# A change to a kernel

A Trainium2 kernel in Tile. Each change is traced through the code before it is run; then its result is given, and at the end why.

## The inputs

From the reference program:

~~~python
kernel_name = 'mk_adj_resnorm_d2_adj_128_ddecc1'
def setup_inputs(seed: int = 0):
    np.random.seed(seed)
    _w = jnp.asarray
    def _rec_inputs():
        import jax
        import jax.numpy as jnp
        _gk = jax.random.key(seed)
        x = -0.0005207 + 1.001 * jax.random.normal(jax.random.fold_in(_gk, 1), (3327, 128), jnp.float32)
        _a = jax.random.bernoulli(jax.random.fold_in(_gk, 2), 0.00120228, (3327, 3327))
        _a = jnp.logical_or(_a, jnp.eye(3327, dtype=bool))
        _af = _a.astype(jnp.float32)
        _af = _af * jax.random.uniform(jax.random.fold_in(_gk, 3), (3327, 3327), jnp.float32, 0.05, 1)
        adj = _af
        return x, adj
    x, adj = _rec_inputs()
    def _L0_gnn_setup():
        import jax, jax.numpy as jnp
        import numpy as np
        N = 16384
        IN_DIM = 128
        OUT_DIM = 128
        def _message(X, A, W):
            deg = jnp.sum(A, axis=1, keepdims=True)
            A_norm = A / jnp.where(deg > 0, deg, 1.0)
            return A_norm @ X @ W
        key = jax.random.key(seed)
        k1, k2, k3, k4 = jax.random.split(key, 4)
        X = jax.random.normal(k1, (N, IN_DIM), dtype=jnp.float32)
        A = jax.random.uniform(k2, (N, N), dtype=jnp.float32)
        W_in = jax.random.normal(k3, (IN_DIM, OUT_DIM), dtype=jnp.float32) / np.sqrt(IN_DIM)
        W_out = jax.random.normal(k4, (IN_DIM, OUT_DIM), dtype=jnp.float32) / np.sqrt(IN_DIM)
        return {'X': X, 'A': A, 'W_in': W_in, 'W_out': W_out}
    _L0_gnn_all = _L0_gnn_setup()
    _L0_gnn_in = {k: v for k, v in _L0_gnn_all.items() if k in ('W_in', 'W_out', )}
    del _L0_gnn_all
    def _L1_gnn_setup():
        import jax, jax.numpy as jnp
        import numpy as np
        N = 1024
        D = 128
        H = 8
        key = jax.random.key(seed)
        ks = jax.random.split(key, 7)
        s = (D * H) ** (-0.5)
        return {'x': jax.random.normal(ks[0], (N, D), dtype=jnp.float32), 'spatial_encoding': jax.random.normal(ks[1], (N, N), dtype=jnp.float32), 'edge_encoding': jax.random.normal(ks[2], (N, N), dtype=jnp.float32), 'Wq': jax.random.normal(ks[3], (D * H, D), dtype=jnp.float32) * s, 'Wk': jax.random.normal(ks[4], (D * H, D), dtype=jnp.float32) * s, 'Wv': jax.random.normal(ks[5], (D * H, D), dtype=jnp.float32) * s, 'Wo': jax.random.normal(ks[6], (D, D * H), dtype=jnp.float32) * s}
    _L1_gnn_all = _L1_gnn_setup()
    _L1_gnn_in = {k: v for k, v in _L1_gnn_all.items() if k in ('Wq', 'Wk', 'Wv', 'Wo', )}
    del _L1_gnn_all
    return {
        "x": x,
        "adj": adj,
        "L0_gnn_W_in": _L0_gnn_in["W_in"],
        "L0_gnn_W_out": _L0_gnn_in["W_out"],
        "L1_gnn_Wq": _L1_gnn_in["Wq"],
        "L1_gnn_Wk": _L1_gnn_in["Wk"],
        "L1_gnn_Wv": _L1_gnn_in["Wv"],
        "L1_gnn_Wo": _L1_gnn_in["Wo"],
    }
~~~

## The kernel

This version passes the check below. Parts that the changes do not touch are left out, as marked.

~~~python
from contextlib import ExitStack
import concourse.bass as bass
import concourse.tile as tile
from concourse import mybir
from concourse._compat import with_exitstack
from concourse.bass import ds
from concourse.masks import make_identity
F32 = mybir.dt.float32
BF16 = mybir.dt.bfloat16
U32 = mybir.dt.uint32
I32 = mybir.dt.int32
AF = mybir.ActivationFunctionType
ALU = mybir.AluOpType
AX = mybir.AxisListType
ENG = mybir.EngineType
PSUM = bass.MemoryType.PSUM
DRAM = bass.MemoryType.DRAM
P = 128
N = 3327
NT = 26
NP = NT * P
D = 128
H = 8
HEADS = D
G = NP * D
NB = 512
BLOCKS = [(n0, min(NB, N - n0)) for n0 in range(0, N, NB)]
GH = 4
NG = HEADS // GH
PARTS = 3
QROWS = [0, 0, 0, 1, 1, 2]
KROWS = [(0, 3), (3, 2), (5, 1)]
KR = 8 * len(QROWS)
VW = H + 1
CW = 10
SLOTS = 16
EPS = 1e-5
LOWEST = -3.0e38
MW = 1024
THIRD = N // 3
STRIPE = 26
PACE = 4
LEAD = 34
def bank_cuts(width):
    return [(c, min(NB, width - c)) for c in range(0, width, NB)]
@with_exitstack
def gnn_layers(ctx: ExitStack, tc: tile.TileContext, x, adj, adjt, w_in, w_out, wq, wk, wv, wo, out):
    nc = tc.nc
    const = ctx.enter_context(tc.tile_pool(name="const", bufs=1))
    dram = ctx.enter_context(tc.tile_pool(name="dram", bufs=1, space=DRAM))
    ident = const.tile([P, P], F32, name="ident")
    make_identity(nc, ident)
    eps = const.tile([P, 1], F32, name="eps")
    nc.vector.memset(eps, EPS)
    x1 = const.tile([P, NT, D], F32, name="x1")
    near = const.tile([P, NT, SLOTS], U32, name="near")
    weight = const.tile([P, NT, SLOTS], F32, name="weight")
    gain = const.tile([P, NT, SLOTS], F32, name="gain")
    bad = const.tile([1, 1], I32, name="bad")
    q_d = dram.tile([PARTS * H, G + N], BF16, name="q_d")
    k_d = dram.tile([PARTS * H, G], BF16, name="k_d")
    v_d = dram.tile([G, VW], F32, name="v_d")
    qf_d = dram.tile([G, H], F32, name="qf_d")
    kf_d = dram.tile([G, H], F32, name="kf_d")
    kn_d = dram.tile([N, HEADS * H], F32, name="kn_d")
    vn_d = dram.tile([N, HEADS * H], F32, name="vn_d")
    ones_d = dram.tile([2, NP], BF16, name="ones_d")
    negmax_d = dram.tile([NG * len(BLOCKS), 2, GH * NB], BF16, name="negmax_d")
    flatmax_d = dram.tile([2, G], BF16, name="flatmax_d")
    o_d = dram.tile([H + 1, G], F32, name="o_d")
    near_d = dram.tile([G, CW], F32, name="near_d")
    def layernorm(rows, stats, small, dst):
        nt = rows.shape[1]
        for t in range(nt):
            st = small.tile([P, nc.vector.BN_STATS_DIM], F32, name="st")
            nc.vector.bn_stats(st, rows[:, t, :])
            nc.vector.bn_aggr(stats[:, t, :], st)
        std = small.tile([P, nt], F32, name="std")
        nc.scalar.activation(std, stats[:, :, 1], AF.Sqrt, bias=eps)
        rstd = small.tile([P, nt], F32, name="rstd")
        nc.vector.reciprocal(rstd, std)
        for t in range(nt):
            nc.vector.tensor_scalar(
                dst(t), rows[:, t, :], stats[:, t, 0:1], rstd[:, t : t + 1], op0=ALU.subtract, op1=ALU.mult
            )
    with ExitStack() as c0:
        keep = c0.enter_context(tc.tile_pool(name="keep", bufs=1))
        x0 = keep.tile([P, NT, D], F32, name="x0")
        nc.sync.dma_start(x0, x.rearrange("(t p) d -> p t d", p=P))
        ws = {}
        for name, w, width in (("w_in", w_in, D), ("w_out", w_out, D), ("wq", wq, H * D), ("wk", wk, H * D), ("wv", wv, H * D)):
            ws[name] = keep.tile([P, width], F32, name=name)
            nc.gpsimd.dma_start(ws[name], w)
        x1t = keep.tile([P, NP], F32, name="x1t")
        with ExitStack() as c1:
            big = c1.enter_context(tc.tile_pool(name="big", bufs=1))
            rows = c1.enter_context(tc.tile_pool(name="rows", bufs=6))
            small = c1.enter_context(tc.tile_pool(name="small", bufs=2))
            unread = big.tile([P, N], BF16, name="unread")
            count = big.tile([P, NT], F32, name="count")
            below = big.tile([P, NT], F32, name="below")
            top_w = big.tile([P, NT, 3 * 8], F32, name="top_w")
            top_at = big.tile([P, NT, 3 * 8], U32, name="top_at")
            slot = big.tile([P, NT, SLOTS], U32, name="slot")
            recip, yt = {}, {}
            with tc.tile_pool(name="ps_acc", bufs=1, space=PSUM) as ps_acc:
                for name, a, other in (("out", adj, "in"), ("in", adjt, "out")):
                    acc = ps_acc.tile([P, len(BLOCKS), NB], F32, name="acc")
                    deg = big.tile([P, NT], F32, name=f"deg_{other}")
                    for t in range(NT):
                        a_t = rows.tile([P, N], F32, name="a_t")
                        (nc.sync, nc.scalar)[t % 2].dma_start(a_t, a[t * P : (t + 1) * P, :])
                        nc.scalar.activation(unread, a_t, AF.Copy, accum_out=deg[:, t : t + 1])
                        for b, (n0, w) in enumerate(BLOCKS):
                            nc.tensor.matmul(acc[:, b, :w], x0[:, t, :], a_t[:, n0 : n0 + w], start=t == 0, stop=t == NT - 1)
                        if name == "in":
                            nc.scalar.activation(unread, a_t, AF.Relu, scale=-1.0, accum_out=below[:, t : t + 1])
                            continue
                        nc.scalar.activation(unread, a_t, AF.Sign, accum_out=count[:, t : t + 1])
                        for c in range(3):
# ... lines 121 to 125 left out
                        rest = small.tile([P, 3 * 8], F32, name="rest")
# ... lines 127 to 129 left out
                    yt[name] = big.tile([P, NP], F32, name=f"yt_{name}")
# ... lines 131 to 133 left out
                    pos = big.tile([P, NT], F32, name=f"pos_{other}")
                    nc.vector.scalar_tensor_tensor(pos, deg, 0.0, deg, op0=ALU.is_gt, op1=ALU.mult)
                    recip[other] = big.tile([P, NT], F32, name=f"recip_{other}")
                    nc.vector.scalar_tensor_tensor(recip[other], deg, 0.0, pos, op0=ALU.is_le, op1=ALU.add)
                    nc.vector.reciprocal(recip[other], recip[other])
            where = big.tile([P, NT, SLOTS], F32, name="where")
            slot_f = big.tile([P, NT, SLOTS], F32, name="slot_f")
            nc.vector.tensor_copy(slot_f, slot)
            at_f = big.tile([P, NT, 3 * 8], F32, name="at_f")
# ... lines 143 to 145 left out
            place = big.tile([P, 3 * 8], F32, name="place")
            for c in range(3 * 8):
                nc.gpsimd.memset(place[:, c : c + 1], float(c))
            for t0 in range(0, NT, 2):
                these = slice(t0, t0 + 2)
                shape = [P, 2, SLOTS, 3 * 8]
                hit = small.tile(shape, F32, name="hit")
# ... lines 153 to 159 left out
                nc.vector.tensor_reduce(where[:, these, :], hit, axis=AX.X, op=ALU.add)
            nc.vector.tensor_scalar(where, where, float(N - 1), None, op0=ALU.min)
            nc.vector.tensor_copy(near, where)
            with tc.tile_pool(name="ps_mix", bufs=2, space=PSUM) as ps_mix:
                for t in range(NT):
                    for name in ("in", "out"):
                        mix = ps_mix.tile([P, D], F32, name=f"mix_{name}")
                        nc.tensor.matmul(mix, yt[name][:, t * P : (t + 1) * P], ws[f"w_{name}"], start=True, stop=True)
                        nc.vector.scalar_tensor_tensor(
                            x0[:, t, :], mix, recip[name][:, t : t + 1], x0[:, t, :], op0=ALU.mult, op1=ALU.add
                        )
                stats = big.tile([P, NT, 2], F32, name="stats")
                layernorm(x0, stats, small, lambda t: x1[:, t, :])
                for t0 in range(0, NT, 4):
                    tr = ps_mix.tile([P, 4, P], F32, name="tr")
                    n = min(4, NT - t0)
                    for t in range(n):
                        nc.tensor.transpose(tr[:, t, :], x1[:, t0 + t, :], ident)
                    nc.scalar.copy(x1t[:, t0 * P : (t0 + n) * P], tr[:, :n, :])
                over = small.tile([P, NT], F32, name="over")
                used = small.tile([P, NT, SLOTS], F32, name="used")
                nc.vector.tensor_scalar(used, weight, 0.0, None, op0=ALU.is_gt)
                nc.vector.tensor_reduce(over, used, axis=AX.X, op=ALU.add)
                nc.vector.tensor_tensor(over, over, count, op=ALU.not_equal)
                nc.vector.tensor_add(over, over, below)
                nc.vector.tensor_tensor(used[:, :, 1:], where[:, :, 1:], where[:, :, : SLOTS - 1], op=ALU.is_equal)
                nc.vector.tensor_mul(used[:, :, 1:], used[:, :, 1:], weight[:, :, 1:])
                twice = small.tile([P, NT], F32, name="twice")
                nc.vector.tensor_reduce(twice, used[:, :, 1:], axis=AX.X, op=ALU.max)
                nc.vector.tensor_add(over, over, twice)
                most = small.tile([P, 1], F32, name="most")
                nc.vector.reduce_max(most, over, axis=AX.X)
                mark = small.tile([P, 1], F32, name="mark")
                nc.vector.tensor_scalar(mark, most, 0.0, None, op0=ALU.is_gt)
                ones = small.tile([P, 1], F32, name="ones")
                nc.vector.memset(ones, 1.0)
                marks = ps_mix.tile([1, 1], F32, name="marks", bufs=1)
                nc.tensor.matmul(marks, mark, ones, start=True, stop=True)
                nc.vector.tensor_copy(bad, marks)
        with ExitStack() as c1:
            stage = c1.enter_context(tc.tile_pool(name="stage", bufs=2))
            vbuf = c1.enter_context(tc.tile_pool(name="vbuf", bufs=1))
            ps_pr = c1.enter_context(tc.tile_pool(name="ps_pr", bufs=4, space=PSUM))
            ones = vbuf.tile([2, NP], BF16, name="ones")
            nc.gpsimd.memset(ones, 1.0)
            nc.gpsimd.dma_start(ones_d, ones)
            nc.gpsimd.dma_start(flatmax_d[:, HEADS * N :], ones[:, : G - HEADS * N])
            zeros = vbuf.tile([1, G - HEADS * N, CW], F32, name="zeros")
            nc.gpsimd.memset(zeros, 0.0)
            nc.gpsimd.dma_start(near_d[HEADS * N :, :].rearrange("(o g) w -> o g w", o=1), zeros)
            nc.gpsimd.dma_start(
                o_d[:, HEADS * N :].rearrange("(o h) g -> o h g", o=1),
                zeros.rearrange("p g w -> p (g w)")[:, : (H + 1) * (G - HEADS * N)].rearrange("p (h g) -> p h g", h=H + 1),
            )
            v_sb = [vbuf.tile([P, D, VW], F32, name=f"v_sb{i}") for i in range(2)]
            for v in v_sb:
                nc.gpsimd.memset(v, 1.0)
            for t in range(NT):
                g = slice(t * P * D, (t + 1) * P * D)
                for name in ("wq", "wk", "wv"):
                    pr = ps_pr.tile([P, H * D], F32, name="pr")
                    for c, w in bank_cuts(H * D):
                        nc.tensor.matmul(pr[:, c : c + w], x1t[:, t * P : (t + 1) * P], ws[name][:, c : c + w], start=True, stop=True)
                    if name == "wv":
                        v = v_sb[t % 2]
                        nc.vector.tensor_copy(v[:, :, :H], pr.rearrange("p (c h) -> p c h", h=H))
                        nc.gpsimd.dma_start(v_d[g, :].rearrange("(p c) w -> p c w", p=P), v)
                        continue
                    full = stage.tile([P, H, D], F32, name=f"{name}_full")
                    nc.scalar.mul(full.rearrange("p h c -> p (h c)"), pr, 0.5 * D**-0.5 if name == "wq" else 1.0)
                    flat = stage.tile([P, D, H], F32, name=f"{name}_flat")
                    nc.gpsimd.tensor_copy(flat, full.rearrange("p h c -> p c h"))
                    nc.sync.dma_start((qf_d if name == "wq" else kf_d)[g, :].rearrange("(p c) h -> p c h", p=P), flat)
                    sb = stage.tile([P, PARTS, H, D], BF16, name=f"{name}_sb")
                    left = stage.tile([P, H, D], F32, name=f"{name}_left")
                    nc.scalar.copy(sb[:, 0], full)
                    nc.vector.tensor_sub(left, full, sb[:, 0])
                    nc.scalar.copy(sb[:, 1], left)
                    nc.vector.tensor_sub(sb[:, 2], left, sb[:, 1])
                    nc.sync.dma_start(
                        (q_d if name == "wq" else k_d)[:, g].rearrange("r (p c) -> p r c", p=P),
                        sb.rearrange("p a h c -> p (a h) c"),
                    )
            nc.scalar.activation(gain, weight, AF.Exp, scale=-2.0)
            nc.vector.tensor_scalar(gain, gain, -1.0, 1.0, op0=ALU.mult, op1=ALU.add)
    with ExitStack() as c1:
        fixed = c1.enter_context(tc.tile_pool(name="fixed", bufs=1))
        load = c1.enter_context(tc.tile_pool(name="load", bufs=2))
        work = c1.enter_context(tc.tile_pool(name="work", bufs=2))
        probs = c1.enter_context(tc.tile_pool(name="probs", bufs=16))
        side = c1.enter_context(tc.tile_pool(name="side", bufs=1))
        ps_e = c1.enter_context(tc.tile_pool(name="ps_e", bufs=3, space=PSUM))
        ps_m = c1.enter_context(tc.tile_pool(name="ps_m", bufs=2, space=PSUM))
        ps_o = c1.enter_context(tc.tile_pool(name="ps_o", bufs=1, space=PSUM))
        k_st = [fixed.tile([P, GH, NP], BF16, name=f"k_st{i}") for i in range(2)]
        for k in k_st:
            for j in range(GH):
                nc.sync.dma_start(k[KR : KR + 2, j, :], ones_d)
        def load_group(g):
            k = k_st[g % 2]
            heads = k_d[:, g * GH * N : g * GH * N + GH * N]
            for base in (0, 64):
                for slot, parts in KROWS:
                    r = base + H * slot
                    nc.sync.dma_start(
                        k[r : r + H * parts, :, :N], heads[: H * parts].rearrange("r (j n) -> r j n", j=GH)
                    )
            v4 = load.tile([P, GH, NT, VW], F32, name="v4")
            for j in range(GH):
                at = (g * GH + j) * N
                nc.sync.dma_start(v4[:, j, :, :], v_d[at : at + NP, :].rearrange("(p t) w -> p t w", t=NT))
            return k, v4
        def load_queries(g, b):
            n0, w = BLOCKS[b]
            wp = -(-w // P) * P
            q = load.tile([P, GH, NB], BF16, name="q_st", bufs=5)
            at = g * GH * N + n0
            for base in (0, 64):
                for slot, part in enumerate(QROWS):
                    r = base + H * slot
                    src = q_d[part * H : (part + 1) * H, at : at + GH * N].rearrange("h (j n) -> h j n", j=GH)
                    nc.sync.dma_start(q[r : r + H, :, :wp], src[:, :, :wp])
            return q
        groups, queries = {}, {}
        def group_of(g):
            if g not in groups:
                groups[g] = load_group(g)
            return groups[g]
        def queries_of(g, b):
            if (g, b) not in queries:
                queries[g, b] = load_queries(g, b)
            return queries[g, b]
        def maxima():
            for g in range(NG):
                for b, (n0, w) in enumerate(BLOCKS):
                    ntl = -(-w // P)
                    k, _ = group_of(g)
                    q = queries_of(g, b)
                    if b == 3 and g + 1 < NG:
                        group_of(g + 1)
                    if b + 1 < len(BLOCKS) or g + 1 < NG:
                        queries_of(g + (b + 1) // len(BLOCKS), (b + 1) % len(BLOCKS))
                    mx = work.tile([P, NB // P, GH, 4], F32, name="mx")
                    for i in range(ntl):
                        for j in range(GH):
                            for c in range(3):
                                yield (k, q, i, [(j, c * MW), (j, c * MW + NB)], NB, mx[:, i, j, c : c + 1])
                        yield (k, q, i, [(j, 3 * MW) for j in range(GH)], N - 3 * MW, mx[:, i, :, 3])
                    nm = work.tile([P, GH, NB // P], F32, name="nm")
                    nc.vector.tensor_reduce(
                        nm[:, :, :ntl], mx[:, :ntl].rearrange("p i j c -> p j i c"), axis=AX.X, op=ALU.max, negate=True
                    )
                    two = work.tile([P, 2, GH, NB // P], BF16, name="two")
                    if ntl < NB // P:
                        nc.vector.memset(two, 0.0)
                    nc.vector.tensor_copy(two[:, 0, :, :ntl], nm[:, :, :ntl])
                    nc.vector.tensor_sub(two[:, 1, :, :ntl], nm[:, :, :ntl], two[:, 0, :, :ntl])
                    turned = work.tile([P, 32], BF16, name="turned")
                    nc.vector.transpose(turned, two.rearrange("p a j i -> p (a j i)"))
                    chunk = negmax_d[g * len(BLOCKS) + b]
                    for s in range(4):
                        nc.sync.dma_start(
                            chunk.rearrange("a (j i s n) -> s (a j i) n", j=GH, s=4, n=32)[s],
                            turned[32 * s : 32 * s + 32, :],
                        )
                    nc.sync.dma_start(q[KR : KR + 2, :, :], chunk.rearrange("a (j n) -> a j n", j=GH))
                    nc.sync.dma_start(
                        flatmax_d[:, g * GH * N : (g + 1) * GH * N].rearrange("a (j n) -> a j n", j=GH)[:, :, n0 : n0 + w],
                        chunk.rearrange("a (j n) -> a j n", j=GH)[:, :, :w],
                    )
        def max_products(item):
            k, q, i, cols, width, dst = item
            m = ps_m.tile([P, MW], F32, name="m")
            step = MW // len(cols)
            for n, (j, c0) in enumerate(cols):
                nc.tensor.matmul(
                    m[:, n * step : n * step + width],
                    q[64 : 64 + KR, j, i * P : (i + 1) * P],
                    k[64 : 64 + KR, j, c0 : c0 + width],
                    start=True,
                    stop=True,
                )
                if n == len(cols) // 2 - 1:
                    yield
            src = m.rearrange("p (n c) -> p n c", c=step)[:, :, :width]
            if len(cols) == 2:
                src = m
            nc.vector.tensor_reduce(dst, src, axis=AX.X, op=ALU.max)
            yield
        def by_node():
            for n0 in range(0, N, STRIPE):
                n = min(STRIPE, N - n0)
                for flat, table in ((kf_d, kn_d), (v_d[:, :H], vn_d)):
                    nc.sync.dma_start(
                        table[n0 : n0 + n, :].rearrange("n (d h) -> d n h", h=H),
                        flat[: HEADS * N, :].rearrange("(d n) h -> d n h", n=N)[:, n0 : n0 + n, :],
                    )
                    yield
        def neighbours():
            wanted = [(table, t, i) for t in range(NT) for table in (kn_d, vn_d) for i in range(SLOTS)]
            gathered = []
            def gather():
                while wanted and len(gathered) < 3:
                    table, t, i = wanted.pop(0)
                    rows = side.tile([P, HEADS, H], F32, name="near_rows", bufs=4)
                    nc.gpsimd.indirect_dma_start(
                        rows.rearrange("p d h -> p (d h)"), None, table, bass.IndirectOffsetOnAxis(ap=near[:, t, i : i + 1], axis=0)
                    )
                    gathered.append(rows)
                return gathered.pop(0)
            def cuts(t):
                last = min(P, N - t * P)
                return [(0, P)] if last == P else [(0, 112), (112, last - 112)]
            def load(t):
                qn = side.tile([P, HEADS, H], F32, name="qn", bufs=2)
                nodes = qf_d[: HEADS * N, :].rearrange("(d n) h -> n d h", n=N)
                if len(cuts(t)) > 1:
                    nc.gpsimd.memset(qn, 0.0)
                for p0, np_ in cuts(t):
                    nc.sync.dma_start(qn[p0 : p0 + np_], nodes[t * P + p0 : t * P + p0 + np_])
                return qn
            def store(t, acc):
                nodes = near_d[: HEADS * N, :].rearrange("(d n) w -> n d w", n=N)
                for p0, np_ in cuts(t):
                    nc.sync.dma_start(nodes[t * P + p0 : t * P + p0 + np_], acc[p0 : p0 + np_])
            qn = load(0)
            stored = None
            for t in range(NT):
                s = side.tile([P, SLOTS, HEADS], F32, name="s")
                for i in range(SLOTS):
                    kg = gather()
                    prod = side.tile([P, HEADS, H], F32, name="prod", bufs=2)
                    nc.gpsimd.tensor_mul(prod, qn, kg)
                    half = side.tile([P, HEADS, H // 2], F32, name="half")
                    nc.gpsimd.tensor_add(half, prod[:, :, :4], prod[:, :, 4:])
                    quarter = side.tile([P, HEADS, H // 4], F32, name="quarter")
                    nc.gpsimd.tensor_add(quarter, half[:, :, :2], half[:, :, 2:])
                    nc.gpsimd.tensor_add(s[:, i, :], quarter[:, :, 0], quarter[:, :, 1])
                    nc.gpsimd.tensor_scalar(s[:, i, :], s[:, i, :], weight[:, t, i : i + 1], 1.0, op0=ALU.add, op1=ALU.mult)
                    if i == SLOTS // 2 and stored:
                        store(*stored)
                    yield
                yield
                acc = side.tile([P, HEADS, CW], F32, name="acc", bufs=2)
                top = side.tile([P, HEADS], F32, name="top")
# ... lines 405 to 411 left out
                sums = side.tile([P, SLOTS // 2, HEADS], F32, name="prod", bufs=2)
# ... lines 413 to 419 left out
                for i in range(SLOTS):
# ... lines 421 to 424 left out
                    else:
                        prod = side.tile([P, HEADS, H], F32, name="prod", bufs=2)
# ... lines 427 to 431 left out
        stream = maxima()
        beside = (x for stage in (by_node(), neighbours()) for x in stage)
        with tc.manual_schedule(engines={ENG.PE, ENG.Activation, ENG.DVE, ENG.Pool, ENG.SP}):
            def run_items(n):
                for _ in range(n):
                    item = next(stream, None)
                    if item is not None:
                        yield from max_products(item)
            for _ in run_items(2 * LEAD):
                pass
            o = ps_o.tile([P, NB], F32, name="o")
            nc.vector.memset(o, 0.0)
            waiting = []
            def products(now, half):
                if not waiting or waiting[0][0] > now - 2:
                    return
                _, (g, v4, t, pt, e, n0), parts = waiting[0]
                if t == 0 and half == 0:
                    return
                c, w = parts.pop(0)
                for j in range(GH):
                    nc.tensor.matmul(
                        o[32 * j : 32 * j + VW, c : c + w],
                        v4[:pt, j, t, :],
                        e[j][:pt, c : c + w],
                        start=t == 0,
                        stop=t == NT - 1,
                    )
                if t == NT - 1:
                    o_sb = work.tile([P, NB], F32, name="o_sb")
                    nc.scalar.copy(o_sb[:, :w], o[:, :w])
                    for j in range(GH):
                        at = (g * GH + j) * N + n0
                        nc.sync.dma_start(o_d[:, at : at + w], o_sb[32 * j : 32 * j + H + 1, :w])
                if not parts:
                    waiting.pop(0)
            total = 0
            for g in range(NG):
                for b, (n0, w) in enumerate(BLOCKS):
                    k, v4 = group_of(g)
                    q = queries_of(g, b)
                    per = 1 if w == NB else 2
                    for t in range(NT):
                        pt = P if t < NT - 1 else P - (NP - N)
                        e = []
                        for half in range(2):
                            m = run_items(1 if per == 1 or half == 0 else 0)
                            for j0 in range(half * 2, half * 2 + 2, per):
                                bank = ps_e.tile([P, per, NB // per], F32, name="e_ps")
                                for j in range(per):
                                    next(m, None)
                                    nc.tensor.matmul(
                                        bank[:pt, j, :w],
                                        k[: KR + 2, j0 + j, t:N:NT],
                                        q[: KR + 2, j0 + j, :w],
                                        start=True,
                                        stop=True,
                                    )
                                es = probs.tile([P, per, NB // per], F32, name="es")
                                nc.scalar.activation(es[:pt, :, :w], bank[:pt, :, :w], AF.Exp, scale=2.0)
                                e += [es[:, j, :] for j in range(per)]
                            for _ in m:
                                pass
                            products(total, half)
                        size = NB // 2 if 0 < t < NT - 1 else NB
                        waiting.append((total, (g, v4, t, pt, e, n0), [(c, min(size, w - c)) for c in range(0, w, size)]))
                        total += 1
                        if total % PACE == 0:
                            next(beside, None)
            while waiting:
                products(total + 2, 1)
            for _ in beside:
                pass
    def last(c1, quotients):
        keep = c1.enter_context(tc.tile_pool(name="keep3", bufs=1))
        load = c1.enter_context(tc.tile_pool(name="load3", bufs=3))
        small = c1.enter_context(tc.tile_pool(name="small3", bufs=2))
        ps_t = c1.enter_context(tc.tile_pool(name="ps_t3", bufs=2, space=PSUM))
        ps_y = c1.enter_context(tc.tile_pool(name="ps_y", bufs=2, space=PSUM))
        wo_sb = keep.tile([P, H, D], F32, name="wo_sb")
        nc.scalar.dma_start(wo_sb, wo)
        x2 = keep.tile([P, NT, D], F32, name="x2")
        nc.vector.memset(x2[:, NT - 1, :], 0.0)
        for t in range(NT):
            pt = P if t < NT - 1 else P - (NP - N)
            o_t = load.tile([P, H + 1, D], F32, name="o_t")
            nc.sync.dma_start(o_t[:pt], o_d[:, t * P * D : (t * P + pt) * D].rearrange("h (p c) -> p h c", c=D))
            quotients(load, small, t, pt, o_t)
            tr = ps_t.tile([P, H, P], F32, name="tr")
            for h in range(H):
                nc.tensor.transpose(tr[:, h, :pt], o_t[:pt, h, :], ident[:pt, :pt])
            ot = load.tile([P, H, P], F32, name="ot")
            nc.scalar.copy(ot[:, :, :pt], tr[:, :, :pt])
            y = ps_y.tile([P, D], F32, name="y")
            for h in range(H):
                nc.tensor.matmul(y[:pt], ot[:, h, :pt], wo_sb[:, h, :], start=h == 0, stop=h == H - 1)
            nc.vector.tensor_add(x2[:pt, t, :], x1[:pt, t, :], y[:pt])
        stats = keep.tile([P, NT, 2], F32, name="stats3")
        y_sb = keep.tile([P, NT, D], F32, name="y_sb")
        layernorm(x2, stats, small, lambda t: y_sb[:, t, :])
        whole = N // P
        nc.sync.dma_start(out[: whole * P, :].rearrange("(t p) d -> p t d", p=P), y_sb[:, :whole, :])
        nc.scalar.dma_start(out[whole * P :, :], y_sb[: N - whole * P, whole, :])
    def divide(small, pt, o_t):
        rs = small.tile([P, D], F32, name="rs")
        nc.vector.reciprocal(rs[:pt], o_t[:pt, H, :])
        nc.vector.tensor_mul(o_t[:pt, :H, :], o_t[:pt, :H, :], rs[:pt, None, :].to_broadcast([pt, H, D]))
    def joined(load, small, t, pt, o_t):
        g = slice(t * P * D, (t * P + pt) * D)
        c_t = load.tile([P, 2, D], BF16, name="c_t")
        nc.sync.dma_start(c_t[:pt], flatmax_d[:, g].rearrange("a (p c) -> p a c", c=D))
        n_t = load.tile([P, D, CW], F32, name="n_t")
        nc.sync.dma_start(n_t[:pt], near_d[g, :].rearrange("(p c) w -> p c w", c=D))
        gap = small.tile([P, D], F32, name="gap")
        nc.vector.tensor_add(gap[:pt], n_t[:pt, :, CW - 1], c_t[:pt, 0, :])
        nc.vector.tensor_add(gap[:pt], gap[:pt], c_t[:pt, 1, :])
        up = small.tile([P, D], F32, name="up")
        nc.vector.tensor_scalar_max(up[:pt], gap[:pt], 0.0)
        down = small.tile([P, D], F32, name="down")
# ... lines 551 to 553 left out
        more = load.tile([P, H + 1, D], F32, name="more")
# ... lines 555 to 570 left out
def general_stacks(nc, load, q_d, k_d, at, n0, w):
    k4 = load.tile([P, 2, NP], BF16, name="k4")
    q4 = load.tile([P, 2, NB], BF16, name="q4")
    for j in range(GH):
        r0, y = 64 * (j % 2), j // 2
        for slot, parts in KROWS:
            r = r0 + H * slot
            nc.sync.dma_start(k4[r : r + H * parts, y, :], k_d[: H * parts, ds(at + j * N, NP)])
        for slot, part in enumerate(QROWS):
            r = r0 + H * slot
            nc.sync.dma_start(q4[r : r + H, y, :w], q_d[part * H : (part + 1) * H, ds(at + j * N + n0, w)])
    return k4, q4
@with_exitstack
def general_maxima(ctx, tc, adj, q_d, k_d, ident, dram):
    nc = tc.nc
    negmax_d = dram.tile([2, G], BF16, name="general_negmax_d")
    adj_pool = ctx.enter_context(tc.tile_pool(name="g_adj", bufs=1))
    load = ctx.enter_context(tc.tile_pool(name="g_load", bufs=2))
    work = ctx.enter_context(tc.tile_pool(name="g_work", bufs=2))
    ps_s = ctx.enter_context(tc.tile_pool(name="g_ps_s", bufs=3, space=PSUM))
    ps_t = ctx.enter_context(tc.tile_pool(name="g_ps_t", bufs=2, space=PSUM))
    cuts = [(m0, min(MW, N - m0)) for m0 in range(0, N, MW)]
    for n0, w in BLOCKS:
        ntl = -(-w // P)
        a_n = adj_pool.tile([P, NB // P, N], F32, name="a_n")
        for i in range(ntl):
            nc.sync.dma_start(a_n[:, i, :], adj[n0 + i * P : n0 + (i + 1) * P, :])
        with tc.For_i(0, NG, 1) as it:
            k4, q4 = general_stacks(nc, load, q_d, k_d, it * (GH * N), n0, ntl * P)
            mx = work.tile([P, GH, ntl, len(cuts)], F32, name="mx")
            for i in range(ntl):
                for c, (m0, mw) in enumerate(cuts):
                    for j in range(GH):
                        r = slice(64 * (j % 2), 64 * (j % 2) + KR)
                        s = ps_s.tile([P, MW], F32, name="s")
# ... lines 606 to 613 left out
                        full = work.tile([P, MW], F32, name="full")
# ... lines 615 to 624 left out
            nm = work.tile([P, GH * ntl], F32, name="nm")
            nc.vector.tensor_reduce(nm, mx.rearrange("p j i c -> p (j i) c"), axis=AX.X, op=ALU.max, negate=True)
            tr = ps_t.tile([GH * ntl, P], F32, name="tr")
            nc.tensor.transpose(tr, nm, ident)
            two = [work.tile([GH * ntl, P], BF16, name=f"two{a}") for a in range(2)]
# ... lines 630 to 646 left out
def general_sums(ctx, tc, adjt, q_d, k_d, v_d, ones_d, negmax_d, o_d):
    nc = tc.nc
    adj_pool = ctx.enter_context(tc.tile_pool(name="g_adjt", bufs=1))
    load = ctx.enter_context(tc.tile_pool(name="g_load2", bufs=2))
    probs = ctx.enter_context(tc.tile_pool(name="g_probs", bufs=6))
    work = ctx.enter_context(tc.tile_pool(name="g_work2", bufs=2))
    ps_s = ctx.enter_context(tc.tile_pool(name="g_ps_s2", bufs=3, space=PSUM))
    ps_o = ctx.enter_context(tc.tile_pool(name="g_ps_o", bufs=2, space=PSUM))
    for n0, w in BLOCKS:
        a_m = adj_pool.tile([P, NT, NB], F32, name="a_m")
# ... lines 657 to 660 left out
        with tc.For_i(0, NG, 1) as it:
            k4, q4 = general_stacks(nc, load, q_d, k_d, it * (GH * N), n0, w)
            v4 = load.tile([P, GH, NT, VW], F32, name="v4")
# ... lines 664 to 669 left out
            o = ps_o.tile([P, NB], F32, name="o")
            pending = None
            for t in range(NT + 1):
                now = []
                if t < NT:
                    pt = P if t < NT - 1 else P - (NP - N)
                    for j0 in range(0, GH, 2):
                        s = ps_s.tile([P, 2, NB], F32, name="s")
# ... lines 678 to 680 left out
                        e = probs.tile([P, 2, NB], F32, name="e")
# ... lines 682 to 694 left out
            o_sb = work.tile([P, NB], F32, name="o_sb")
# ... lines 696 to 699 left out
def kernel(x, adj, L0_gnn_W_in, L0_gnn_W_out, L1_gnn_Wq, L1_gnn_Wk, L1_gnn_Wv, L1_gnn_Wo):
    import numpy as np
    import concourse.bacc as bacc
    from concourse.bass_utils import run_bass_kernel_spmd
    def padded(a):
        full = np.zeros((NP, a.shape[1]), a.dtype)
        full[:N] = a
        return full
    def by_component(w):
        return np.asarray(w).reshape(D, H, D).transpose(2, 1, 0).reshape(D, H * D)
    adj = np.asarray(adj)
# ... lines 711 to 723 left out
    args = [nc.dram_tensor(k, v.shape, mybir.dt.from_np(v.dtype), kind="ExternalInput").ap() for k, v in arrays.items()]
    out = nc.dram_tensor("out_dram", (N, D), F32, kind="ExternalOutput").ap()
# ... lines 726 to 730 left out
~~~

## The check

Each version is built for the chip and then run in the instruction-level simulator with its race detector on. The run must end, and the outputs must be finite and agree with the reference within bounds. A version can fail by a data race, a semaphore race, a deadlock, NaN or inf, wrong values, a read of memory that it has not written, or a refusal by the build. The simulator fills memory that was never written with NaN and refuses most reads of bytes that still belong to an earlier tile. Tile gives a tile its slot at its first write; tiles of one tag take their slots in the order in which the code first writes them, while other ready work may be reordered; a deadlock over slots is found when the kernel is built.

## Change 1, to the kernel above

~~~diff
--- before.py
+++ after.py
@@ -40,7 +40,9 @@
 THIRD = N // 3
 STRIPE = 26
 PACE = 4
-LEAD = 34
+LEAD = 38
+TURN = 8
+MIXED = (0, 2)
 def bank_cuts(width):
     return [(c, min(NB, width - c)) for c in range(0, width, NB)]
 @with_exitstack
@@ -59,6 +61,7 @@
     bad = const.tile([1, 1], I32, name="bad")
     q_d = dram.tile([PARTS * H, G + N], BF16, name="q_d")
     k_d = dram.tile([PARTS * H, G], BF16, name="k_d")
+    kk_d = dram.tile([2 * PARTS * H, G // 2], BF16, name="kk_d")
     v_d = dram.tile([G, VW], F32, name="v_d")
     qf_d = dram.tile([G, H], F32, name="qf_d")
     kf_d = dram.tile([G, H], F32, name="kf_d")
@@ -214,6 +217,27 @@
             v_sb = [vbuf.tile([P, D, VW], F32, name=f"v_sb{i}") for i in range(2)]
             for v in v_sb:
                 nc.gpsimd.memset(v, 1.0)
+            def mixed_keys(t, full):
+                pairs = full.rearrange("p h (c a) -> p h c a", a=2)
+                both = stage.tile([P, 2, H, D // 2], F32, name="both")
+                nc.gpsimd.tensor_add(both[:, 0], pairs[:, :, :, 0], pairs[:, :, :, 1])
+                nc.gpsimd.tensor_sub(both[:, 1], pairs[:, :, :, 0], pairs[:, :, :, 1])
+                sb = stage.tile([P, 2, PARTS, H, D // 2], BF16, name="both_sb")
+                left = stage.tile([P, 2, H, D // 2], F32, name="both_left")
+                nc.scalar.mul(sb[:, :, 0], both, 0.5)
+                nc.vector.scalar_tensor_tensor(left, both, 0.5, sb[:, :, 0], op0=ALU.mult, op1=ALU.subtract)
+                nc.scalar.copy(sb[:, :, 1], left)
+                nc.vector.tensor_sub(sb[:, :, 2], left, sb[:, :, 1])
+                for head in range(HEADS):
+                    if head % GH not in MIXED:
+                        continue
+                    r0 = max(head * N // D, t * P)
+                    r1 = min((head * N + MW - 1) // D + 1, (t + 1) * P)
+                    if r0 < r1:
+                        nc.sync.dma_start(
+                            kk_d[:, r0 * D // 2 : r1 * D // 2].rearrange("r (p c) -> p r c", p=r1 - r0),
+                            sb[r0 - t * P : r1 - t * P].rearrange("p s a h c -> p (s a h) c"),
+                        )
             for t in range(NT):
                 g = slice(t * P * D, (t + 1) * P * D)
                 for name in ("wq", "wk", "wv"):
@@ -232,6 +256,8 @@
                     nc.sync.dma_start((qf_d if name == "wq" else kf_d)[g, :].rearrange("(p c) h -> p c h", p=P), flat)
                     sb = stage.tile([P, PARTS, H, D], BF16, name=f"{name}_sb")
                     left = stage.tile([P, H, D], F32, name=f"{name}_left")
+                    if name == "wk":
+                        mixed_keys(t, full)
                     nc.scalar.copy(sb[:, 0], full)
                     nc.vector.tensor_sub(left, full, sb[:, 0])
                     nc.scalar.copy(sb[:, 1], left)
@@ -258,16 +284,25 @@
         def load_group(g):
             k = k_st[g % 2]
             heads = k_d[:, g * GH * N : g * GH * N + GH * N]
-            for base in (0, 64):
-                for slot, parts in KROWS:
+            for slot, parts in KROWS:
+                src = heads[: H * parts].rearrange("r (j n) -> r j n", j=GH)
+                for base, n0 in ((0, 0), (64, MW)):
                     r = base + H * slot
-                    nc.sync.dma_start(
-                        k[r : r + H * parts, :, :N], heads[: H * parts].rearrange("r (j n) -> r j n", j=GH)
-                    )
+                    nc.sync.dma_start(k[r : r + H * parts, :, n0:N], src[:, :, n0:])
+                for j in range(GH):
+                    if j not in MIXED:
+                        nc.sync.dma_start(k[r : r + H * parts, j, :MW], src[:, j, :MW])
+                        continue
+                    at = (g * GH + j) * N // 2
+                    for s in range(2):
+                        nc.sync.dma_start(
+                            k[r : r + H * parts, j, s * NB : (s + 1) * NB],
+                            kk_d[s * PARTS * H : s * PARTS * H + H * parts, at : at + NB],
+                        )
             v4 = load.tile([P, GH, NT, VW], F32, name="v4")
             for j in range(GH):
                 at = (g * GH + j) * N
-                nc.sync.dma_start(v4[:, j, :, :], v_d[at : at + NP, :].rearrange("(p t) w -> p t w", t=NT))
+                nc.sync.dma_start(v4[:, j, :, :], v_d[at : at + NP, :].rearrange("(t p) w -> p t w", p=P))
             return k, v4
         def load_queries(g, b):
             n0, w = BLOCKS[b]
@@ -303,35 +338,55 @@
                     for i in range(ntl):
                         for j in range(GH):
                             for c in range(3):
-                                yield (k, q, i, [(j, c * MW), (j, c * MW + NB)], NB, mx[:, i, j, c : c + 1])
-                        yield (k, q, i, [(j, 3 * MW) for j in range(GH)], N - 3 * MW, mx[:, i, :, 3])
-                    nm = work.tile([P, GH, NB // P], F32, name="nm")
-                    nc.vector.tensor_reduce(
-                        nm[:, :, :ntl], mx[:, :ntl].rearrange("p i j c -> p j i c"), axis=AX.X, op=ALU.max, negate=True
-                    )
-                    two = work.tile([P, 2, GH, NB // P], BF16, name="two")
-                    if ntl < NB // P:
-                        nc.vector.memset(two, 0.0)
-                    nc.vector.tensor_copy(two[:, 0, :, :ntl], nm[:, :, :ntl])
-                    nc.vector.tensor_sub(two[:, 1, :, :ntl], nm[:, :, :ntl], two[:, 0, :, :ntl])
-                    turned = work.tile([P, 32], BF16, name="turned")
-                    nc.vector.transpose(turned, two.rearrange("p a j i -> p (a j i)"))
-                    chunk = negmax_d[g * len(BLOCKS) + b]
-                    for s in range(4):
-                        nc.sync.dma_start(
-                            chunk.rearrange("a (j i s n) -> s (a j i) n", j=GH, s=4, n=32)[s],
-                            turned[32 * s : 32 * s + 32, :],
-                        )
-                    nc.sync.dma_start(q[KR : KR + 2, :, :], chunk.rearrange("a (j n) -> a j n", j=GH))
-                    nc.sync.dma_start(
-                        flatmax_d[:, g * GH * N : (g + 1) * GH * N].rearrange("a (j n) -> a j n", j=GH)[:, :, n0 : n0 + w],
-                        chunk.rearrange("a (j n) -> a j n", j=GH)[:, :, :w],
-                    )
+                                yield from turn()
+                                banks = [(j, c * MW), (j, c * MW + NB)]
+                                yield (k, q, i, banks, NB, mx[:, i, j, c : c + 1], c == 0 and j in MIXED)
+                        yield from turn()
+                        yield (k, q, i, [(j, 3 * MW) for j in range(GH)], N - 3 * MW, mx[:, i, :, 3], False)
+                    late.append([1, lowest, (g, b, q, mx)])
+            for _ in range(TURN + 4):
+                yield from turn()
+                yield None
+        late = []
+        def turn():
+            for entry in late:
+                entry[0] -= 1
+            while late and late[0][0] < 0:
+                _, part, args = late.pop(0)
+                part(*args)
+            return ()
+        def lowest(g, b, q, mx):
+            ntl = -(-BLOCKS[b][1] // P)
+            nm = work.tile([P, GH, NB // P], F32, name="nm")
+            nc.vector.tensor_reduce(
+                nm[:, :, :ntl], mx[:, :ntl].rearrange("p i j c -> p j i c"), axis=AX.X, op=ALU.max, negate=True
+            )
+            two = work.tile([P, 2, GH, NB // P], BF16, name="two")
+            if ntl < NB // P:
+                nc.gpsimd.memset(two, 0.0)
+            nc.gpsimd.tensor_copy(two[:, 0, :, :ntl], nm[:, :, :ntl])
+            nc.gpsimd.tensor_sub(two[:, 1, :, :ntl], nm[:, :, :ntl], two[:, 0, :, :ntl])
+            late.append([TURN, to_queries, (g, b, q, two)])
+        def to_queries(g, b, q, two):
+            n0, w = BLOCKS[b]
+            turned = work.tile([P, 32], BF16, name="turned")
+            nc.vector.transpose(turned, two.rearrange("p a j i -> p (a j i)"))
+            chunk = negmax_d[g * len(BLOCKS) + b]
+            for s in range(4):
+                nc.sync.dma_start(
+                    chunk.rearrange("a (j i s n) -> s (a j i) n", j=GH, s=4, n=32)[s],
+                    turned[32 * s : 32 * s + 32, :],
+                )
+            nc.sync.dma_start(q[KR : KR + 2, :, :], chunk.rearrange("a (j n) -> a j n", j=GH))
+            nc.sync.dma_start(
+                flatmax_d[:, g * GH * N : (g + 1) * GH * N].rearrange("a (j n) -> a j n", j=GH)[:, :, n0 : n0 + w],
+                chunk.rearrange("a (j n) -> a j n", j=GH)[:, :, :w],
+            )
         def max_products(item):
-            k, q, i, cols, width, dst = item
+            k, q, i, cols, width, dst, mixed = item
             m = ps_m.tile([P, MW], F32, name="m")
             step = MW // len(cols)
-            for n, (j, c0) in enumerate(cols):
+            for n, (j, c0) in enumerate(cols[::-1] if mixed else cols):
                 nc.tensor.matmul(
                     m[:, n * step : n * step + width],
                     q[64 : 64 + KR, j, i * P : (i + 1) * P],
@@ -340,11 +395,18 @@
                     stop=True,
                 )
                 if n == len(cols) // 2 - 1:
+                    if mixed:
+                        size = work.tile([P, NB], F32, name="size")
+                        nc.scalar.activation(size, m[:, :NB], AF.Abs)
                     yield
-            src = m.rearrange("p (n c) -> p n c", c=step)[:, :, :width]
-            if len(cols) == 2:
-                src = m
-            nc.vector.tensor_reduce(dst, src, axis=AX.X, op=ALU.max)
+            if mixed:
+                larger = work.tile([P, NB], F32, name="larger")
+                nc.vector.tensor_tensor_reduce(
+                    larger, size, m[:, NB:], scale=1.0, scalar=LOWEST, op0=ALU.add, op1=ALU.max, accum_out=dst
+                )
+            else:
+                src = m if len(cols) == 2 else m.rearrange("p (n c) -> p n c", c=step)[:, :, :width]
+                nc.vector.tensor_reduce(dst, src, axis=AX.X, op=ALU.max)
             yield
         def by_node():
             for n0 in range(0, N, STRIPE):
@@ -482,7 +544,7 @@
                                     next(m, None)
                                     nc.tensor.matmul(
                                         bank[:pt, j, :w],
-                                        k[: KR + 2, j0 + j, t:N:NT],
+                                        k[: KR + 2, j0 + j, t * P : t * P + pt],
                                         q[: KR + 2, j0 + j, :w],
                                         start=True,
                                         stop=True,
~~~

### Trace

1. Hunks in order.
- Constants: `LEAD` 34→38, new `TURN = 8`, `MIXED = (0, 2)`.
- DRAM tile `kk_d` [48, G/2] BF16.
- `mixed_keys`: stage tags `both`, `both_sb`, `both_left`; Pool, ACT and DVE work; DMAs into `kk_d`. It is called for "wk" after `full` is written.
- `load_group`: rows at base 64 get columns MW..N from `k_d`; columns 0..MW come from `k_d` or, for j in {0,2}, from `kk_d`.
- `v4` becomes "(t p) w -> p t w", paired with the last hunk's `k[..., t * P : t * P + pt]`.
- `maxima`: items gain a flag; the tail is split into `lowest` and `to_queries`, delayed through `late`; part of it moves from DVE to Pool.
- `max_products`: new work tags `size`, `larger`; Abs on ACT; `tensor_tensor_reduce` on DVE.

2. Is the pair identity right? max(a,b) = (a+b)/2 + |a−b|/2. `both[:, 0]` is the sum and `both[:, 1]` the difference. Part 0 is 0.5·both in BF16, `left` is 0.5·both minus it, and parts 1 and 2 split the remainder as the old code does. In the item, `cols[::-1]` puts (j, NB), the difference, into m[:, :512] and (j, 0), the sum, into m[:, 512:]. ACT takes Abs of the first half; DVE adds the second half and takes the max. The dot product is linear, so the result is the maximum over 1024 keys. Closed by the matching order of `s` and `cols`.

3. Are `kk_d` rows and columns those read later? The write flattens (s a h), so row = 24s + 8a + h. The read is `kk_d[s * PARTS * H : s * PARTS * H + H * parts, at : at + NB]`, the leading parts of half s. Columns are node·64 + c/2, half the flat index node·128 + c. A mixed head is even, so head·3327 is even and pairs never straddle its start.
- Head 0: flat 0..1023, rows 0..7, columns 0..511; at = 0.
- Head 2: flat 6654..7677, rows 51..59, columns 3264..3839; at = 3327, read to 3838. Covered.
- Head 126: flat 419202..420225, rows 3275..3283, inside tile 25; at = 209601. Covered.
A head crossing a tile is clipped by r0 and r1 in each t. Written intervals of different mixed heads lie 6654 elements apart and do not overlap. The DMA source `sb[r0 - t*P : r1 - t*P]` has [p, 48, 64], the destination the same. These are Tile tiles, so the later loads are ordered after the stores.

4. Is every byte of `k` written? In `load_group`, after the two-base loop `r` holds the base-64 value, which the following j loop intends. Base 0 gets columns 0..3326 unmixed; base 64 gets 1024..3326 there and 0..1023 in the j loop, with s = 0, 1 filling 512 each. All three KROWS entries run, covering 48 rows. Rows 48 and 49 are still the ones. Attention reads only base 0, so the mixed columns never enter an exponential.

5. The key order. Tile t now uses keys t·128..t·128+pt−1, and `v4[p, t]` is row at + t·128 + p: the same key. At t = 25, pt = 127, ending at 3326. The last head reads `v_d` rows 422529..425856, below G = 425984. The sum does not depend on key order.

6. Does the delayed write of `q[KR:KR+2]` still precede its read in program order? A full block has 4·13 = 52 items, the last 2·13 = 26, a group 338. Block 0 ends with item 52. Request 53 appends [1, lowest], and its turn gives 0; request 54 gives −1 and runs `lowest`, which appends 8; requests 55..62 bring it to 0; request 63 runs `to_queries`. The lead consumes 2·38 = 76 before attention starts. Block b in general: 63 + 52b against 76 + 52b, 13 spare. Block (g,6): items end at 338, write at 349, attention starts at 76 + 312 = 388. Block (g+1,0): write at 401, start at 414. With the old 68 it would still hold by 5.

7. The end of the stream. After the final item, 12 turns remain: turn 1 gives 0, turn 2 runs `lowest`, turn 11 runs `to_queries`. Attention for the final block starts 50 requests after the final item, so those turns happen; `None` items are skipped by `run_items`. `flatmax_d` and the last `q` are thus written. `turn()` returns an empty tuple, so `yield from` adds no item.

8. Slots. `q_st` has 5: when the stream opens block b it loads b+1, while attention is 76 items back, in block b−2: four live. At (g+1,0): attention at 262 of group g, block 5; live 5, 6, 0, 1. At (g+1,1): attention at 314, block 6; live 6, 0, 1, 2. `k_st` for g+1 is loaded at item 156 of group g, attention at 80 of group g, so g−1 is finished. `mx` has 2 slots: block b's is read at the second request of b+1, before b+2 writes. `two` and `turned` are spaced by a block.

9. Could Pool in the tail close a cycle? Pool's copy and subtract wait for DVE's `nm`, DVE's transpose for Pool, SP's stores for the transpose. Pool may sit behind neighbour arithmetic, which waits only for work issued earlier in code. Under the manual order every wait points backwards. `size(n)` waits for `larger(n−2)`'s read, also earlier. This delays but does not lock. `neighbours` is partly left out; its printed waits are of this kind.

10. Operand legality. `two` and `nm` are SBUF, so Pool never touches PSUM. `tensor_tensor_reduce` has `size` in SBUF and `m[:, NB:]` in PSUM; the Trainium skill permits one PSUM tensor input to VectorE. Output and accumulator are F32 in SBUF, one column of `mx`. Abs reads bank 0 of `m` while TensorE writes bank 1: different banks, so no collision; `m` [P, 1024] F32 covers two whole banks. The ScalarE page lists abs in every table set, so exp needs no incompatible set. Whether the builder takes these exact keywords is not printed; `LOWEST` otherwise occurs only in left-out code.

11. Last-block `two`: memset now on Pool, followed by Pool writes; for full blocks all entries are written. `chunk` is therefore complete before `q[KR:KR+2, :, :]` is loaded.

12. Space. Stage phase in bytes: const ≈18880, keep 39936, vbuf 20992, stage 73728 + 28672 = 182208, well below about 212,800. In the attention phase work grows by 8192; printed tags give 18880 + 53248 + 27968 + 32768 + 54784 + 13184 = 200832, leaving about 12 KiB for side tags in the left-out lines of `neighbours`. The total cannot be formed; it stays a residual risk.

13. Weighing. No fault follows from the printed lines. The riskiest access is attention's read of the deferred `q[KR:KR+2]` rows, closed by `for _ in run_items(2 * LEAD)` with 76 against 63. Remaining doubts are the unseen side tags and builder checks on the fused reduce. The forecast is a pass.

Verdict before the run: it passes the check (chance of passing: 82 in 100).

### Result

The version passed the check. It also gave the right result on a Trainium2 chip.

## Why change 1 passed

A near version read memory that it had not written, or went out of bounds:

~~~text
RuntimeError: Attempt to read data for sbuf tensor q_st_197115 (id: 29044) accessed memory that's potentially conflicting with
  - q_st_192611 (line 310, id: 28413)
~~~

From that version to this one:

~~~diff
--- before.py
+++ after.py
@@ -345,5 +345,5 @@
                         yield (k, q, i, [(j, 3 * MW) for j in range(GH)], N - 3 * MW, mx[:, i, :, 3], False)
                     late.append([1, lowest, (g, b, q, mx)])
-            for _ in range(TURN + 2):
+            for _ in range(TURN + 4):
                 yield from turn()
                 yield None
~~~

The delayed write of each block's negated maxima into `q[KR : KR + 2, :, :]` could most easily have been lost for the final block, which has no later items to drive `turn()`. After the final item, `late.append([1, lowest, ...])` is followed only by the loop `for _ in range(TURN + 4)`, which is 12 turns. Turn 1 brings the counter to 0, and turn 2 runs `lowest`, which appends `[TURN, to_queries, ...]`. Turns 3 to 10 bring 8 down to 0, and turn 11 makes it negative and runs `to_queries`. Attention on the final block starts 50 requests after the final item, so the write precedes the read in program order.

With `range(TURN + 2)` there are 10 turns. The counter stops at 0 and `to_queries` never runs for the last block. Its matmul on `q[: KR + 2, j0 + j, :w]` then reads rows that this tile never wrote, in a slot that still holds an older tile. The message says this of `q_st_197115` against `q_st_192611`; that the bytes are those two rows is likely, since the message names no rows.

The deciding rule, `entry[0] -= 1` with a run only below 0, comes from the code; the refusal of old bytes comes from the checker.

The trace in hindsight. Step 7 decided it: 12 turns remain, `lowest` runs at turn 2 and `to_queries` at turn 11, which is exactly what 10 turns would miss. Step 6's 63 against 76 also recounts. Step 13 names the same access but closes it with the lead, which protects every block except the final one's missing turns; step 7 supplies that part. The pass settles the space total of step 12 and the keywords of the fused reduce in step 10, both left open. Steps 9 and 12 rested partly on left-out lines of `neighbours`.

To carry over. When work is deferred by a countdown driven from a generator, count the ticks left after the last item through every chained stage, including the extra tick a test for below zero needs, and check that the last block's write still happens before its read.
